# A change to a kernel

A Trainium2 kernel in raw Bass. Each change is traced through the code before it is run; then its result is given, and at the end why.

## The inputs

From the reference program:

~~~python
kernel_name = 'mk_prb_d1_jaxref_r4_b363d1'
_drawn_inputs = setup_inputs
def setup_inputs(seed: int=0):
    np.random.seed(seed)
    _w = jnp.asarray
    def _L0_attn_setup():
        import jax, jax.numpy as jnp
        import numpy as np
        BSZ, L, D, N = (2, 512, 256, 16)
        key = jax.random.key(seed)
        ks = jax.random.split(key, 6)
        x = jax.random.normal(ks[0], (BSZ, L, D), dtype=jnp.float32)
        A = -0.5 - 0.5 * jax.random.uniform(ks[1], (D, N), dtype=jnp.float32)
        s = 1.0 / np.sqrt(D)
        W_delta = jax.random.normal(ks[2], (D, D), dtype=jnp.float32) * s
        delta_bias = jnp.zeros((D,), dtype=jnp.float32)
        W_B = jax.random.normal(ks[3], (D * N, D), dtype=jnp.float32) * s
        W_C = jax.random.normal(ks[4], (D * N, D), dtype=jnp.float32) * s
        return {'x': x, 'A': A, 'W_delta': W_delta, 'delta_bias': delta_bias, 'W_B': W_B, 'W_C': W_C}
    _L0_attn_in = _L0_attn_setup()
    def _L0_ffn_setup():
        import jax, jax.numpy as jnp
        import numpy as np
        E = 8
        K = 2
        D = 256
        P = 1024
        key = jax.random.key(seed)
        ks = jax.random.split(key, 8)
        s = lambda fan_in: 1.0 / np.sqrt(fan_in)
        x = jax.random.normal(ks[0], (2, 512, D), dtype=jnp.float32)
        W1 = jax.random.normal(ks[1], (E, D, P), dtype=jnp.float32) * s(D)
        b1 = jax.random.normal(ks[2], (E, P), dtype=jnp.float32) * 0.01
        W2 = jax.random.normal(ks[3], (E, P, D), dtype=jnp.float32) * s(P)
        b2 = jax.random.normal(ks[4], (E, D), dtype=jnp.float32) * 0.01
        Wr = jax.random.normal(ks[5], (D, E), dtype=jnp.float32) * s(D)
        br = jax.random.normal(ks[6], (E,), dtype=jnp.float32) * 0.01
        return {'x': x, 'W1': W1, 'b1': b1, 'W2': W2, 'b2': b2, 'Wr': Wr, 'br': br}
    _L0_ffn_in = _L0_ffn_setup()
    _d = {'L0_attn_x': _L0_attn_in['x'], 'L0_attn_A': _L0_attn_in['A'], 'L0_attn_W_delta': _L0_attn_in['W_delta'], 'L0_attn_delta_bias': _L0_attn_in['delta_bias'], 'L0_attn_W_B': _L0_attn_in['W_B'], 'L0_attn_W_C': _L0_attn_in['W_C'], 'L0_ffn_W1': _L0_ffn_in['W1'], 'L0_ffn_b1': _L0_ffn_in['b1'], 'L0_ffn_W2': _L0_ffn_in['W2'], 'L0_ffn_b2': _L0_ffn_in['b2'], 'L0_ffn_Wr': _L0_ffn_in['Wr'], 'L0_ffn_br': _L0_ffn_in['br']}
    _x0 = _d['L0_attn_x']
    _d['L0_attn_x'] = jax.random.normal(jax.random.fold_in(jax.random.key(seed), 1), (2, 2048, 256), dtype=_x0.dtype)
    del _x0
    return _d
def setup_inputs(seed=0):
    import zlib
    import numpy as np
    out = dict(_drawn_inputs(seed))
    spreads = {'L0_attn_delta_bias': (0.0, 0.1)}
    factors = {'L0_ffn_b1': 38.052, 'L0_ffn_b2': 25.632, 'L0_ffn_br': 5.714}
    for name, (base, spread) in spreads.items():
        noise = np.random.default_rng([zlib.crc32(name.encode()), seed]).standard_normal(out[name].shape)
        drawn = base * np.exp(spread * noise) if base else spread * noise
        out[name] = jnp.asarray(drawn.astype(out[name].dtype))
    for name, factor in factors.items():
        out[name] = (out[name] * factor).astype(out[name].dtype)
    return out
~~~

## The kernel

This version passes the check below. Parts that the changes do not touch are left out, as marked.

~~~python
from contextlib import ExitStack
import concourse.bass as bass
import concourse.mybir as mybir
from concourse.alu_op_type import AluOpType as ALU
F32 = mybir.dt.float32
F16 = mybir.dt.float16
I32 = mybir.dt.int32
U32 = mybir.dt.uint32
ACT = mybir.ActivationFunctionType
AX = mybir.AxisListType
P = 128
B, L, D = 2, 2048, 256
T = B * L
N = 16
E = 8
F = 1024
KC = D // P
FC = F // P
NT = T // P
CH = 512
CT = CH // P
NCH = T // CH
RCH = L // CH
EPS = 1e-5
WSCALE = 64.0
BT = 256
BS = BT // P
NBLK = 2 * T // BT + E - 1
# ... lines 29 to 31 left out
TILES = KC * N
PIECE = 1024
NPIECE = 4
class Chain:
    def __init__(self, eng, sem):
        self.eng, self.sem, self.n = eng, sem, 0
    def run(self, ins):
        self.n += 1
        ins.then_inc(self.sem, 1)
        self.eng.wait_ge(self.sem, self.n)
def project_z(nc, keep, out, c, done):
    for hf in range(KC):
        k = 0
        for kc in range(KC):
            for a, b in ((0, 0), (0, 1), (1, 0)):
                k += 1
                ins = nc.tensor.matmul(out[hf][:], keep["Wd"][:, a, kc, hf * P:(hf + 1) * P],
                                       keep["xT"][:, bass.ds(c, 1), b, kc, :].squeeze(1),
                                       start=(k == 1), stop=(k == 3 * KC))
    ins.then_inc(done, 1)
def softplus_parts(nc, act, keep, src, z_ready, z_count, chain, chain_at, taken, ln_done):
    act.wait_ge(z_ready, z_count)
    for hf in range(KC):
        bias = keep["dbias"][:, hf:hf + 1]
        nc.scalar.activation(keep["zt"][:, hf], src[hf][:], ACT.Abs, scale=1.0 / WSCALE, bias=bias).then_inc(chain, 1)
        ins = nc.scalar.activation(keep["rel"][:, hf], src[hf][:], ACT.Relu, scale=1.0 / WSCALE, bias=bias)
        if taken is not None:
            ins.then_inc(taken, 1)
    act.wait_ge(chain, chain_at + KC)
    nc.scalar.activation(keep["zt"][:], keep["zt"][:], ACT.Exp, scale=-1.0).then_inc(chain, 1)
    act.wait_ge(chain, chain_at + (KC + 1))
    nc.scalar.activation(keep["zt"][:], keep["zt"][:], ACT.Ln, bias=1.0).then_inc(ln_done, 1)
def prologue(nc, io, keep, banks, ctx):
    def sb(name, shape, dt):
        return ctx.enter_context(nc.sbuf_tensor(name, shape, dt))
    def sem(name):
        return ctx.enter_context(nc.semaphore(name))
    GN = 2
    GW = GN * D
# ... lines 71 to 76 left out
    Wd = keep["Wd"]
# ... lines 78 to 93 left out
    rel, zt, dcur = keep["rel"], keep["zt"], keep["dcur"]
# ... lines 95 to 116 left out
    xt_done = [[sem(f"xt_done{par}{kc}") for kc in range(KC)] for par in range(2)]
# ... lines 118 to 123 left out
    z_chain = sem("z_chain")
# ... lines 125 to 128 left out
    WB = keep["WB"][:].rearrange("p h c n d -> p h c (n d)")
    WC = keep["WC"][:].rearrange("p h c n d -> p h c (n d)")
    xT = keep["xT"]
# ... lines 132 to 139 left out
    before = sb("before", [P, E], F32)
# ... lines 141 to 147 left out
    def xt_at(part, kc, i, par, lo=0, n=CH):
# ... lines 149 to 155 left out
    def _(sp):
# ... lines 157 to 164 left out
        with sp.Fori(0, NG // 2) as i:
            for par in range(2):
                at = i * (2 * GW) + par * GW
                sp.wait_ge(b_lo, i * 2 + (par + 1))
                sp.dma_start(stB[:, par], wb_v[:, :, bass.ds(at, GW)]).then_inc(b_in[par], 16)
                sp.wait_ge(c_lo, i * 2 + (par + 1))
                sp.dma_start(stC[:, par], wc_v[:, :, bass.ds(at, GW)]).then_inc(c_in[par], 16)
        sp.wait_ge(zero_set, 1)
        sp.dma_start(io["xs"].rearrange("(p r) d -> p r d", p=P),
                     zero[:].bitcast(F16).unsqueeze(1).broadcast_to([P, NSLOT // P, 2 * D])).then_inc(
                         keep["zeros_out"], 16)
    @block.gpsimd
    def _(pool):
# ... lines 178 to 202 left out
        def c_low(i):
            for par in range(2):
                pool.wait_ge(c_hi, i * 2 + (par + 1))
                at = i * (2 * GW) + par * GW
# ... lines 207 to 214 left out
        nc.gpsimd.tensor_tensor(dcur[:, 0], rel[:, 0], zt[:, 0], ALU.add).then_inc(delta_ready, 1)
        pool.wait_ge(delta_ready, 1)
    @block.scalar
    def _(act):
        act.wait_ge(small_in, 80)
        nc.scalar.activation(stWd[:], stWd[:], ACT.Copy, scale=WSCALE).then_inc(act_chain, 1)
        nc.scalar.activation(stWr[:], stWr[:], ACT.Copy, scale=WSCALE).then_inc(act_chain, 1)
        act.wait_ge(act_chain, 2)
        nc.scalar.activation(Wd[:, 0], stWd[:], ACT.Copy).then_inc(wd_hi, 1)
        nc.scalar.activation(Wr[:, 0], stWr[:], ACT.Copy).then_inc(wd_hi, 1)
        act.wait_ge(var_ready, 1)
        nc.scalar.activation(std[:], var[:], ACT.Sqrt).then_inc(std_ready, 1)
        def weight_group(i, par):
            at = i * (2 * GW) + par * GW
            act.wait_ge(b_in[par], i * 16 + 16)
            nc.scalar.activation(WB[:, 0, :, bass.ds(at, GW)], stB[:, par], ACT.Copy, scale=WSCALE).then_inc(b_hi, 1)
            act.wait_ge(c_in[par], i * 16 + 16)
            nc.scalar.activation(stC[:, par], stC[:, par], ACT.Copy, scale=WSCALE).then_inc(c_scaled, 1)
            act.wait_ge(c_scaled, i * 2 + (par + 1))
            nc.scalar.activation(WC[:, 0, :, bass.ds(at, GW)], stC[:, par], ACT.Copy).then_inc(c_hi, 1)
        def high_rows(i):
            for par in range(2):
                act.wait_ge(xn_ready, i * 2 + (par + 1))
                nc.scalar.activation(row_at(0, i, par), xcur[:, par], ACT.Copy).then_inc(row_hi, 1)
        def weights_and_copy(i, ahead):
# ... lines 240 to 244 left out
            nc.scalar.activation(xt_at(slice(0, 2), 0, i, 0), turned_parts(0, 0), ACT.Copy).then_inc(xt_done[0][0], 1)
# ... lines 246 to 254 left out
    def _(dve):
        v = nc.vector
        dve.sem_inc(b_lo, 2)
        for par, kc in ((0, 1), (1, 0), (1, 1)):
            dve.sem_inc(xt_done[par][kc], 1)
# ... lines 260 to 286 left out
        v.tensor_tensor(Wd[:, 1], stWd[:], Wd[:, 0], ALU.subtract).then_inc(wd_lo, 1)
        v.tensor_tensor(Wr[:, 1], stWr[:], Wr[:, 0], ALU.subtract).then_inc(wd_lo, 1)
        def normalise(i):
            for par in range(2):
                dve.wait_ge(row_lo, i * 2 + (par + 1))
                for q in range(CT):
                    t = i * (2 * CT) + (par * CT + q)
                    ins = v.tensor_scalar(xcur[:, par, q, :], xall[:, bass.ds(t, 1), :].rearrange("p a b -> p (a b)"),
                                          mean[:, bass.ds(t, 1)], rstd[:, bass.ds(t, 1)],
                                          ALU.subtract, ALU.mult)
                ins.then_inc(xn_ready, 1)
        def weights_and_copy(i, ahead):
            for par in range(2):
                at = i * (2 * GW) + par * GW
                dve.wait_ge(b_hi, i * 2 + (par + 1))
                v.scalar_tensor_tensor(WB[:, 1, :, bass.ds(at, GW)], stB[:, par], WSCALE, WB[:, 0, :, bass.ds(at, GW)],
                                       ALU.mult, ALU.subtract).then_inc(b_lo, 1)
            if ahead:
                normalise(i + 1)
            for par, kc in ((0, 1), (1, 0), (1, 1)):
                dve.wait_ge(xt_ready, i * (2 * KC) + (par * KC + kc + 1))
                v.tensor_scalar(xt_at(slice(0, 2), kc, i, par), turned_parts(par, kc), 1.0, None,
                                ALU.mult).then_inc(xt_done[par][kc], 1)
# ... lines 310 to 313 left out
        dve.wait_ge(sc_ready, NCH)
# ... lines 315 to 334 left out
        last = cs[:, :, NT - 1]
# ... lines 336 to 348 left out
        ch.run(v.tensor_tensor(off[:], off[:], before[:], ALU.subtract))
        ch.run(v.tensor_tensor(cs[:], cs[:], off[:].unsqueeze(2).broadcast_to([P, E, NT]), ALU.add))
        for k, oh in ((0, oh1), (1, oh2)):
            ch.run(v.tensor_tensor(tmp[:], oh[:], cs[:].rearrange("p e i -> p i e"), ALU.mult))
            ch.run(v.tensor_reduce(slotf[:, k, :], tmp[:], AX.X, ALU.add))
        ch.run(v.tensor_copy(keep["slot"][:], slotf[:]))
        ch.run(v.tensor_tensor(cmpe[:], endb[:].unsqueeze(1).broadcast_to([P, NBLK, E]),
                               blk[:].unsqueeze(2).broadcast_to([P, NBLK, E]), ALU.is_le))
        ch.run(v.tensor_reduce(ebf[:], cmpe[:], AX.X, ALU.add))
        ch.run(v.tensor_scalar(keep["eblk"][:], ebf[:], float(E - 1), None, ALU.min))
        dve.wait_ge(gap_exp, 1)
        ch.run(v.tensor_scalar(top[:], keep["w"][:, 1, :], 1.0, None, ALU.add))
        ch.run(v.reciprocal(keep["w"][:, 0, :], top[:]))
        ch.run(v.tensor_tensor(keep["w"][:, 1, :], keep["w"][:, 1, :], keep["w"][:, 0, :], ALU.mult))
    @block.tensor
    def _(pe):
        mm = nc.tensor.matmul
        pe.wait_ge(consts, 3)
        pe.wait_ge(wd_lo, 2)
        with pe.Fori(0, NCH // 2) as i:
            for par in range(2):
# ... lines 370 to 372 left out
                for kc in range(KC):
                    for b in range(2):
                        for q in range(CT):
                            t = bass.ds(i * (2 * CT) + (par * CT + q), 1)
                            ins = nc.tensor.transpose(turned_parts(par, kc)[:, b, q * P:(q + 1) * P],
                                                      rows[:, t, b, kc * P:(kc + 1) * P].squeeze(1), ident16[:])
                    ins.then_inc(xt_ready, 1)
            for par in range(2):
                for done in xt_done[par]:
                    pe.wait_ge(done, i + 2)
                for q in range(CT):
                    n = 0
                    for kc in range(KC):
                        for a, b in ((0, 0), (0, 1), (1, 0), (1, 1)):
                            n += 1
                            ins = mm(banks[6][:, bass.ds(i * (2 * CT * E) + (par * CT + q) * E, E)],
                                     xt_at(a, kc, i, par, q * P, P), Wr[:, b, kc, :],
                                     start=(n == 1), stop=(n == 4 * KC))
                ins.then_inc(sc_ready, 1)
        project_z(nc, keep, banks[4:6], 0, z_ready)
        pe.wait_ge(cnt_ready, 1)
        mm(banks[7][:, 0:E], tri[:], rowc[:], start=True, stop=True)
        mm(banks[7][:, E:2 * E], ones[:], rowc[:], start=True, stop=True).then_inc(cnt_sum, 1)
def expert_of(eng, keep, b):
    return eng.value_load(keep["eblk"][0:1, bass.ds(b, 1)], min_val=0, max_val=E - 1)
# ... lines 398 to 431 stand in the diff
    def sb(name, shape, dt):
# ... lines 433 to 443 stand in the diff
    state = sb("state", [P, TILES], F32)
# ... lines 445 to 457 stand in the diff
    w1 = xflat[:, 0:2048].bitcast(F16).rearrange("p (c h f) -> p c h f", c=KC, h=2)
    w2 = xflat[:, 2048:4096].bitcast(F16).rearrange("p (c h f d) -> p c h f d", c=2, h=2, f=FC // 2)
    h32 = xflat[:, 4096:6144].rearrange("p (f s) -> p f s", f=FC)
    hs = [xflat[:, 6144:8192].bitcast(F16).rearrange("p (a f s) -> p a f s", a=2, f=FC),
          xT[:, 0:2].rearrange("p r a c t -> p (r a c t)").rearrange("p (a f s) -> p a f s", a=2, f=FC)]
    gat = xT[:, 2:6].rearrange("p r a c t -> p (r a c t)").bitcast(F32).rearrange(
        "p (g q k d) -> p g q k d", g=2, q=CT, k=2)
    fb = [xT[:, 6].rearrange("p a c t -> p (a c t)").bitcast(F32).rearrange("p (q d) -> p q d", q=CT),
          stage[:, 3 * PIECE:4 * PIECE].rearrange("p (q d) -> p q d", q=CT)]
    a_ready = sem("a_ready")
    em1_done = sem("em1_done")
    ax_done = sem("ax_done")
    B_ready = sem("B_ready")
    C_ready = sem("C_ready")
    ux_done = sem("ux_done")
    h_done = sem("h_done")
    hc_done = sem("hc_done")
    c_taken = sem("c_taken")
    state_saved = sem("state_saved")
    x32_done = sem("x32_done")
    z_chain = sem("z_chain")
    ln_done = sem("ln_done")
    delta_done = sem("delta_done")
    piece_in = [sem("piece_in0"), sem("piece_in1")]
    piece_out = [sem("piece_out0"), sem("piece_out1")]
    p_scaled = sem("p_scaled")
# ... lines 484 to 491 stand in the diff
    y_out = [sem("y_out0"), sem("y_out1")]
    H_done = sem("H_done")
    gelu_done = sem("gelu_done")
    hi_done = sem("hi_done")
    lo_done = sem("lo_done")
    base_in = sem("base_in")
    base_out = sem("base_out")
    fb_in = [sem("fb_in0"), sem("fb_in1")]
    fb_out = [sem("fb_out0"), sem("fb_out1")]
# ... lines 501 to 507 stand in the diff
        return g // TILES, g % TILES // N, g % N
    def chunk_tokens(c):
        return slice(c * CT, (c + 1) * CT)
# ... lines 511 to 517 stand in the diff
    def _(sp):
        def load_piece(k):
            ex, pc, par = k // NPIECE, k % NPIECE, k % 2
            if k >= 2:
                sp.wait_ge(p_lo, k - 1)
            if pc < KC:
                sp.dma_start(wst[:, par, :], io["W1"][ex, pc * P:(pc + 1) * P, :]).then_inc(piece_in[par], 16)
            else:
                fc = (pc - KC) * (FC // 2)
                sp.dma_start(wst[:, par, :].rearrange("p (c d) -> p c d", d=D),
                             io["W2"][ex, fc * P:(fc + FC // 2) * P, :].rearrange("(c p) d -> p c d", p=P))\
# ... lines 529 to 533 left out
        def load_w1(b):
            ex = expert_of(sp, keep, b)
            if b >= 1:
                sp.wait_ge(H_done, b * PAIRS)
            if b >= 2:
                sp.wait_ge(gelu_done, (b - 1) * FC)
            sp.dma_start(w1, io["wsplit"][bass.ds(ex, 1), :, 0:KC].rearrange("a p c h f -> p (a c) h f"))\
                .then_inc(w1_in, 16)
            sp.dma_start(b1[:, b % 2], io["b1"][bass.ds(ex, 1)].rearrange("a p c -> p (a c)")).then_inc(w1_in, 16)
# ... lines 543 to 568 stand in the diff
            if i == 0:
                sp.wait_ge(C_ready, (NCH - 1) * TILES)
            if i >= 2:
                sp.wait_ge(fb_out[i % 2], i // 2 * 16)
            if i == NCH - 2:
                sp.wait_ge(base_out, (NCH - 1) * 16)
            sp.dma_start(fb[i % 2], io["mid"][:, chunk_tokens(i), :]).then_inc(fb_in[i % 2], 16)
        def store_rows(i):
            sp.wait_ge(row_added, (i + 1) * 2 * CT)
            sp.dma_start(io["out_tok"][:, chunk_tokens(i), :], fb[i % 2]).then_inc(fb_out[i % 2], 16)
        load_piece(0)
        load_piece(1)
        for g in range(TILE_N):
            c, s = divmod(g, TILES)
            if g >= 3 and g % 2 == 1 and (g - 3) // 2 < SPLITS:
                k = (g - 3) // 2
                store_piece(k)
                if k + 2 < SPLITS:
                    load_piece(k + 2)
            if g == 2 * SPLITS + 4:
                for par in range(2):
                    sp.wait_ge(piece_out[par], SPLITS // 2 * 16)
                sp.wait_ge(scattered, 2 * NT * 16)
                load_slots(0)
                load_slots(1)
                load_w1(0)
                load_w2(0)
            if s == 20:
# ... lines 597 to 623 stand in the diff
        sp.wait_ge(fb_out[1], (NCH // 2 - 1) * 16)
        sp.wait_ge(base_out, NCH * 16)
    @block.scalar
    def _(act):
        def exp_tile(g):
            c, hf, n = tile(g)
            if n == 0:
                act.wait_ge(delta_done, c * KC + hf if c else hf)
            if g >= AR:
                act.wait_ge(h_done, g - AR + 1)
            nc.scalar.activation(aexp[:, g % AR], dcur[:, hf, :], ACT.Exp,
# ... lines 635 to 643 stand in the diff
            nc.scalar.activation(state[:, s:s + 1], hb[:, g % HR, CH - 1:CH], ACT.Copy).then_inc(state_saved, 1)
        def scale_piece(k):
            par = k % 2
            act.wait_ge(piece_in[par], (k // 2 + 1) * 16)
            nc.scalar.activation(wst[:, par, :], wst[:, par, :], ACT.Copy, scale=WSCALE).then_inc(p_scaled, 1)
        def high_piece(k):
            par = k % 2
            if k >= 2:
                act.wait_ge(piece_out[par], k // 2 * 16)
            act.wait_ge(p_scaled, k + 1)
            nc.scalar.activation(whl[:, par, 0, :], wst[:, par, :], ACT.Copy).then_inc(p_hi, 1)
# ... lines 655 to 689 stand in the diff
        for g in range(LEAD):
            exp_tile(g)
        for g in range(LEAD - 1):
# ... lines 693 to 704 stand in the diff
                else:
                    high_piece(g // 2)
            if g >= 1 and z_part(g - 1) is not None:
# ... lines 708 to 720 stand in the diff
            if c or hf:
                pool.wait_ge(ax_done, c * TILES + hf * N - N if c == 0 else (c - 1) * TILES + hf * N + N)
            nc.gpsimd.tensor_tensor(x32[:, hf], xT[:, c, 0, hf], xT[:, c, 1, hf], ALU.add).then_inc(x32_done, 1)
# ... lines 724 to 734 stand in the diff
                pool.wait_ge(ln_done, c)
            nc.gpsimd.tensor_tensor(dcur[:, hf], rel[:, hf], zt[:, hf], ALU.add).then_inc(delta_done, 1)
        def low_piece(k):
            par = k % 2
            pool.wait_ge(p_hi, k + 1)
            nc.gpsimd.tensor_tensor(whl[:, par, 1, :], wst[:, par, :], whl[:, par, 0, :],
                                    ALU.subtract).then_inc(p_lo, 1)
        def low_h(b, q):
            fs = slice(q * (FC // 2), (q + 1) * (FC // 2))
            pool.wait_ge(hi_done, b * 2 + q + 1)
            nc.gpsimd.tensor_tensor(hs[b % 2][:, 1, fs, :], h32[:, fs, :], hs[b % 2][:, 0, fs, :],
                                    ALU.subtract).then_inc(lo_done, 1)
        def gather(i, j):
            q, k = j // 2, j % 2
            if j == 0:
                if i == 0:
                    for par in range(2):
                        pool.wait_ge(y_out[par], (NBLK + 1 - par) // 2 * 16)
                if i >= 2:
                    pool.wait_ge(row_added, (i - 1) * 2 * CT)
            t = i * CT + q
# ... lines 756 to 760 left out
        for g in range(TILE_N):
            c, s = divmod(g, TILES)
            times_x(g)
            if s == 2:
                add_delta(c, 1)
            if s == 5:
                restore_x(c, 1)
            if s == 22 and c + 1 < NCH:
# ... lines 769 to 801 stand in the diff
            first = c % RCH == 0
            saved = (c // RCH * (RCH - 1) + c % RCH - 1) * TILES + s + 1
            if g >= HR:
                cp = (g - HR) // TILES
                if cp % RCH != RCH - 1:
# ... lines 807 to 821 stand in the diff
        def acc_op(g):
            c, hf, n = tile(g)
            if n == 0:
                return
# ... lines 826 to 848 stand in the diff
            if j == 0:
                dve.wait_ge(gathered[i % 2], (i // 2 + 1) * 2 * CT * 16)
                if i == NCH - 1:
                    dve.wait_ge(base_in, NCH * 16)
                else:
                    dve.wait_ge(fb_in[i % 2], (i // 2 + 1) * 16)
            t = i * CT + q
            if k == 1:
                dve.wait_ge(row_added, i * 2 * CT + j - CT + 1)
            v.scalar_tensor_tensor(rows[:, q], gat[:, i % 2, q, k], keep["w"][:, k, t:t + 1], rows[:, q],
                                   ALU.mult, ALU.add).then_inc(row_added, 1)
# ... lines 860 to 867 stand in the diff
                ux_op(g + 1)
            scan_op(g)
# ... lines 870 to 883 stand in the diff
    @block.tensor
    def _(pe):
        mm = nc.tensor.matmul
        def project(bank, W, g, done):
            c, hf, n = tile(g)
            k = 0
            for kc in range(KC):
                for a, b in ((0, 0), (0, 1), (1, 0)):
                    k += 1
                    ins = mm(bank[:], W[:, a, kc, n, hf * P:(hf + 1) * P], xT[:, c, b, kc, :],
# ... lines 894 to 975 stand in the diff
                project_z(*z_part(g))
        for half in range(2):
            turn_rows(NCH - 1, half)
def program(nc, io):
    io["xs"] = nc.dram_tensor("xs", [NSLOT, 2 * D], F16).ap()
    io["ys"] = nc.dram_tensor("ys", [NSLOT, D], F32).ap()
    io["mid"] = nc.dram_tensor("mid", [P, NT, D], F32).ap()
    io["wsplit"] = nc.dram_tensor("wsplit", [E, P, NPIECE, 2, PIECE], F16).ap()
    io["x_tok"] = io["x"].rearrange("b (i p) d -> p (b i) d", p=P)
    io["out_tok"] = io["out"].rearrange("b (i p) d -> p (b i) d", p=P)
    with ExitStack() as ctx:
        keep = {}
        def kp(name, shape, dt):
            keep[name] = ctx.enter_context(nc.sbuf_tensor(f"k_{name}", shape, dt))
        kp("WB", [P, 2, KC, N, D], F16)
        kp("WC", [P, 2, KC, N, D], F16)
        kp("xT", [P, NCH, 2, KC, CH], F16)
        kp("Wd", [P, 2, KC, D], F16)
        kp("rel", [P, KC, CH], F32)
        kp("zt", [P, KC, CH], F32)
        kp("dcur", [P, KC, CH], F32)
# ... lines 997 to 1000 left out
        kp("ident16", [P, P], F16)
        kp("zero", [P, D], F32)
        kp("w", [P, 2, NT], F32)
        kp("slot", [P, 2, NT], U32)
        kp("eblk", [P, NBLK], I32)
        kp("x", [P, NT, D], F32)
        keep["rows"] = keep["x"][:].bitcast(F16).rearrange("p t (a d) -> p t a d", a=2)
        keep["zeros_out"] = ctx.enter_context(nc.semaphore("zeros_out"))
        banks = [ctx.enter_context(nc.psum_tensor(f"bank{i}", [P, 512], F32)) for i in range(8)]
        with ExitStack() as c1:
            prologue(nc, io, keep, banks, c1)
        with ExitStack() as c1:
            scan_and_experts(nc, io, keep, banks, c1)
def kernel(**inputs):
# ... lines 1015 to 1018 left out
    arrays = {
# ... lines 1020 to 1023 left out
        "WBT": a["L0_attn_W_B"].reshape(D, N, D).transpose(2, 1, 0).reshape(D, N * D),
# ... lines 1025 to 1040 left out
~~~

## The check

Each version is built for the chip and then run in the instruction-level simulator with its race detector on. The run must end, and the outputs must be finite and agree with the reference within bounds. A version can fail by a data race, a semaphore race, a deadlock, NaN or inf, wrong values, a read of memory that it has not written, or a refusal by the build. The simulator fills memory that was never written with NaN and refuses most reads of bytes that still belong to an earlier tile.

## Change 1, to the kernel above

~~~diff
--- before.py
+++ after.py
@@ -398,34 +398,46 @@
 TILE_N = NCH * TILES
 E0 = 74
 STEP = 4
-F0 = E0 + STEP * NBLK + 3
+E_END = E0 + STEP * NBLK
+F0 = E_END + 4
 SPLITS = E * NPIECE
 def block_at(g, shift):
     b, r = divmod(g - E0 - shift, STEP)
     return b if r == 0 and 0 <= b < NBLK else None
 def turn_block(g):
-    return 0 if g == E0 - 1 else block_at(g, 1 - STEP) if g > E0 else None
-def down_block(g):
-    return block_at(g, 2 + STEP)
+    return 0 if g == E0 - 2 else block_at(g, -STEP) if g >= E0 else None
+def down_part(g):
+    for s in range(BS):
+        b = block_at(g, STEP + 2 + s)
+        if b is not None:
+            return b, s
+    return None
 def z_part(g):
     c, s = divmod(g, TILES)
     return (c + 1, (s - 13) // 4) if s in (13, 17) and c + 1 < NCH else None
 def row_part(g):
     c, s = divmod(g, TILES)
     return (c - 1, (s - 5) // 4) if s in (5, 9) and c >= 1 else None
-def shared_bank_uses():
+def turn_bank_uses():
     order = []
     for g in range(TILE_N):
         if turn_block(g) is not None:
             order.append(("turn", turn_block(g)))
-        if down_block(g) is not None:
-            order.append(("down", down_block(g)))
         if row_part(g) is not None:
             order.append(("row",) + row_part(g))
         if z_part(g) is not None:
             order.append(("z",) + z_part(g))
     order += [("row", NCH - 1, 0), ("row", NCH - 1, 1)]
     return {name: i for i, name in enumerate(order)}
+def tile_banks(always, spare):
+    last, bank, before = {}, [], []
+    for g in range(TILE_N):
+        allowed = always + ([spare] if g < E0 - 2 or g >= E_END else [])
+        pick = min(allowed, key=lambda k: last.get(k, -1))
+        bank.append(pick)
+        before.append(last.get(pick))
+        last[pick] = g
+    return bank, before
 def expert_of(eng, keep, b):
     return eng.value_load(keep["eblk"][0:1, b:b + 1], min_val=0, max_val=E - 1)
 def scan_and_experts(nc, io, keep, banks, ctx):
@@ -433,11 +445,10 @@
         return ctx.enter_context(nc.sbuf_tensor(name, shape, dt))
     def sem(name):
         return ctx.enter_context(nc.semaphore(name))
-    AR, ER, XR, HR, BR, CR = 6, 2, 2, 3, 3, 2
+    AR, MR, HR = 6, 5, 3
     LEAD = AR - 1
     aexp = sb("aexp", [P, AR, CH], F32)
-    em1 = sb("em1", [P, ER, CH], F32)
-    ax = sb("ax", [P, XR, CH], F32)
+    ax = sb("ax", [P, MR, CH], F32)
     hb = sb("hb", [P, HR, CH], F32)
     x32 = sb("x32", [P, KC, CH], F32)
     ysum = sb("ysum", [P, 2, KC, CH], F32)
@@ -445,13 +456,16 @@
     base = sb("base", [P, CT, D], F32)
     stage = sb("stage", [P, 4 * PIECE], F32)
     b1 = sb("b1", [P, 2, FC], F32)
-    Bps, Cps, Hps, Sps = banks[0:3], banks[3:5], banks[5:7], banks[7]
+    xbt1 = sb("xbt1", [P, 2, KC, BT], F16)
+    Hps, Yps, Tps = banks[4:6], banks[6], banks[7]
+    b_bank, b_before = tile_banks([0, 1], 4)
+    c_bank, c_before = tile_banks([2, 3], 5)
     xT, WB, WC, A = keep["xT"], keep["WB"], keep["WC"], keep["A"]
     rel, zt, dcur, xrows = keep["rel"], keep["zt"], keep["dcur"], keep["x"]
     wst = stage[:, 0:2 * PIECE].rearrange("p (r f) -> p r f", r=2)
     whl = stage[:, 2 * PIECE:4 * PIECE].bitcast(F16).rearrange("p (r h f) -> p r h f", r=2, h=2)
     xb = stage[:, 0:PIECE].bitcast(F16).rearrange("p (r s d) -> p r s d", r=2, s=BS)
-    xbt = stage[:, PIECE:PIECE + 512].bitcast(F16).rearrange("p (a c s) -> p a c s", a=2, c=KC)
+    xbt = [stage[:, PIECE:PIECE + 512].bitcast(F16).rearrange("p (a c s) -> p a c s", a=2, c=KC), xbt1[:]]
     b2 = stage[:, PIECE + 512:2 * PIECE].rearrange("p (r d) -> p r d", r=2)
     yo = stage[:, 2 * PIECE:3 * PIECE].rearrange("p (r s d) -> p r s d", r=2, s=BS)
     xflat = xrows[:].rearrange("p t d -> p (t d)")
@@ -484,8 +498,10 @@
     p_hi = sem("p_hi")
     p_lo = sem("p_lo")
     scattered = sem("scattered")
-    shared_made = sem("shared_made")
-    shared_taken = sem("shared_taken")
+    turn_made = sem("turn_made")
+    turn_taken = sem("turn_taken")
+    y_made = sem("y_made")
+    y_taken = sem("y_taken")
     w1_in = sem("w1_in")
     w2_in = sem("w2_in")
     xb_in = [sem("xb_in0"), sem("xb_in1")]
@@ -501,7 +517,7 @@
     gathered = [sem("gathered0"), sem("gathered1")]
     row_added = sem("row_added")
     PAIRS = FC // 2
-    USE = shared_bank_uses()
+    USE = turn_bank_uses()
     ys_v = io["ys"].rearrange("(b s p) d -> p b s d", s=BS, p=P)
     xs_v = io["xs"].rearrange("(b s p) d -> p b s d", s=BS, p=P)
     def tile(g):
@@ -511,7 +527,7 @@
     def products(g):
         return g + 1 - (g // N + 1)
     def finish_part(g):
-        i, r = divmod(g - F0, 3)
+        i, r = divmod(g - F0, 2)
         return (i, r) if 0 <= i < NCH else None
     block = ctx.enter_context(nc.Block())
     @block.sync
@@ -543,26 +559,26 @@
         def load_w2(b):
             ex = expert_of(sp, keep, b)
             if b >= 1:
-                sp.wait_ge(shared_made, USE["down", b - 1] + 1)
+                sp.wait_ge(y_made, b)
             if b >= 2:
-                sp.wait_ge(shared_taken, USE["down", b - 2] + 1)
+                sp.wait_ge(y_taken, b - 1)
             sp.dma_start(w2.rearrange("p c h f d -> p c h (f d)"),
                          io["wsplit"][bass.ds(ex, 1), :, KC:NPIECE].rearrange("a p c h f -> p (a c) h f"))\
                 .then_inc(w2_in, 16)
             sp.dma_start(b2[:, b % 2], io["b2"][bass.ds(ex, 1), :].broadcast_to([P, D])).then_inc(w2_in, 16)
         def load_slots(b):
             if b >= 2:
-                sp.wait_ge(shared_made, USE["turn", b - 2] + 1)
+                sp.wait_ge(turn_made, USE["turn", b - 2] + 1)
             sp.dma_start(xb[:, b % 2], xs_v[:, b]).then_inc(xb_in[b % 2], 16)
         def store_block(b):
-            sp.wait_ge(shared_taken, USE["down", b] + 1)
+            sp.wait_ge(y_taken, b + 1)
             sp.dma_start(ys_v[:, b], yo[:, b % 2]).then_inc(y_out[b % 2], 16)
         def load_base(c):
             if c >= 1:
                 sp.wait_ge(base_out, c * 16)
             sp.dma_start(base[:], io["x_tok"][:, chunk_tokens(c), :]).then_inc(base_in, 16)
         def store_base(c):
-            sp.wait_ge(shared_taken, USE["row", c, 1] + 1)
+            sp.wait_ge(turn_taken, USE["row", c, 1] + 1)
             dst = io["mid"] if c < NCH - 1 else io["out_tok"]
             sp.dma_start(dst[:, chunk_tokens(c), :], base[:]).then_inc(base_out, 16)
         def load_rows(i):
@@ -597,27 +613,26 @@
                 load_base(c)
             if s == 10 and c >= 1:
                 store_base(c - 1)
-            b = block_at(g, 1)
+            b = block_at(g, 2)
             if b is not None and b + 1 < NBLK:
                 load_w1(b + 1)
-            b = block_at(g, 2)
             if b is not None and b + 3 < NBLK:
                 load_slots(b + 3)
-            if b == 0:
-                load_slots(2)
-            b = block_at(g, 3 + STEP)
+            b = block_at(g, STEP + 4)
             if b is not None:
-                store_block(b)
                 if b + 1 < NBLK:
                     load_w2(b + 1)
-            part = finish_part(g)
+                store_block(b)
+            if g == E0:
+                load_slots(2)
+            part = finish_part(g - 6)
+            if part is not None and part[1] == 0 and part[0] < NCH - 1:
+                store_rows(part[0])
+            part = finish_part(g - 2)
             if part is not None and part[1] == 0 and part[0] < NCH - 1:
                 load_rows(part[0])
-            part = finish_part(g - 5)
-            if part is not None and part[1] == 0 and part[0] < NCH - 1:
-                store_rows(part[0])
         for i in range(NCH - 1):
-            if F0 + 3 * i + 5 >= TILE_N:
+            if F0 + 2 * i + 6 >= TILE_N:
                 store_rows(i)
         store_base(NCH - 1)
         sp.wait_ge(fb_out[0], NCH // 2 * 16)
@@ -635,9 +650,9 @@
                                  scale=A[:, hf, n:n + 1]).then_inc(a_ready, 1)
         def less_one(g):
             act.wait_ge(a_ready, g + 1)
-            if g >= ER:
-                act.wait_ge(ax_done, g - ER + 1)
-            nc.scalar.activation(em1[:, g % ER], aexp[:, g % AR], ACT.Copy, bias=-1.0).then_inc(em1_done, 1)
+            if g >= MR:
+                act.wait_ge(ux_done, g - MR + 1)
+            nc.scalar.activation(ax[:, g % MR], aexp[:, g % AR], ACT.Copy, bias=-1.0).then_inc(em1_done, 1)
         def save_state(g):
             act.wait_ge(h_done, g + 1)
             s = g % TILES
@@ -655,35 +670,35 @@
         def take_z(c, hf):
             if hf == 0:
                 act.wait_ge(delta_done, (c - 1) * KC + 1)
-            act.wait_ge(shared_made, USE["z", c, hf] + 1)
+            act.wait_ge(turn_made, USE["z", c, hf] + 1)
             bias = keep["dbias"][:, hf:hf + 1]
-            nc.scalar.activation(zt[:, hf], Sps[:], ACT.Abs, scale=1.0 / WSCALE, bias=bias).then_inc(z_chain, 1)
-            nc.scalar.activation(rel[:, hf], Sps[:], ACT.Relu, scale=1.0 / WSCALE, bias=bias).then_inc(shared_taken, 1)
+            nc.scalar.activation(zt[:, hf], Tps[:], ACT.Abs, scale=1.0 / WSCALE, bias=bias).then_inc(z_chain, 1)
+            nc.scalar.activation(rel[:, hf], Tps[:], ACT.Relu, scale=1.0 / WSCALE, bias=bias).then_inc(turn_taken, 1)
         def softplus(c):
             act.wait_ge(z_chain, (c - 1) * (KC + 1) + KC)
             nc.scalar.activation(zt[:], zt[:], ACT.Exp, scale=-1.0).then_inc(z_chain, 1)
             act.wait_ge(z_chain, c * (KC + 1))
             nc.scalar.activation(zt[:], zt[:], ACT.Ln, bias=1.0).then_inc(ln_done, 1)
         def take_x(b):
-            act.wait_ge(shared_made, USE["turn", b] + 1)
+            act.wait_ge(turn_made, USE["turn", b] + 1)
+            if b >= 2:
+                act.wait_ge(H_done, (b - 1) * PAIRS)
+            nc.scalar.activation(xbt[b % 2].rearrange("p a c s -> p (a c s)"), Tps[:].bitcast(F16),
+                                 ACT.Copy).then_inc(turn_taken, 1)
+        def gelus(b, q):
+            act.wait_ge(w1_in, (b + 1) * 32)
             if b >= 1:
-                act.wait_ge(H_done, b * PAIRS)
-            nc.scalar.activation(xbt.rearrange("p a c s -> p (a c s)"), Sps[:].bitcast(F16),
-                                 ACT.Copy).then_inc(shared_taken, 1)
-        def gelus(b):
-            act.wait_ge(w1_in, (b + 1) * 32)
-            for fc in range(FC):
+                act.wait_ge(lo_done, (b - 1) * 2 + q + 1)
+            for fc in range(q * (FC // 2), (q + 1) * (FC // 2)):
                 if fc % 2 == 0:
                     act.wait_ge(H_done, b * PAIRS + fc // 2 + 1)
-                if fc % (FC // 2) == 0 and b >= 1:
-                    act.wait_ge(lo_done, (b - 1) * 2 + fc // (FC // 2) + 1)
                 nc.scalar.activation(h32[:, fc, :], Hps[fc // 2 % 2][:, fc % 2 * BT:(fc % 2 + 1) * BT],
                                      ACT.Gelu_apprx_tanh, bias=b1[:, b % 2, fc:fc + 1],
                                      scale=1.0 / WSCALE).then_inc(gelu_done, 1)
         def high_h(b, q):
             act.wait_ge(gelu_done, b * FC + (q + 1) * (FC // 2))
             if b >= 2:
-                act.wait_ge(shared_made, USE["down", b - 2] + 1)
+                act.wait_ge(y_made, b - 1)
             fs = slice(q * (FC // 2), (q + 1) * (FC // 2))
             nc.scalar.activation(hs[b % 2][:, 0, fs, :], h32[:, fs, :], ACT.Copy).then_inc(hi_done, 1)
         act.wait_ge(keep["zeros_out"], 16)
@@ -693,12 +708,23 @@
             less_one(g)
         for g in range(TILE_N):
             c, s = divmod(g, TILES)
-            if g + LEAD < TILE_N:
+            first, second = block_at(g, 1), block_at(g, 2)
+            if first is not None:
+                gelus(first, 0)
+                high_h(first, 0)
+            if second is not None:
+                gelus(second, 1)
+                high_h(second, 1)
+                if g - 1 + LEAD < TILE_N:
+                    exp_tile(g - 1 + LEAD)
+            if g >= 1 and (g - 1) // TILES % RCH != RCH - 1:
+                save_state(g - 1)
+            if g >= 1 and turn_block(g - 1) is not None:
+                take_x(turn_block(g - 1))
+            if first is None and g + LEAD < TILE_N:
                 exp_tile(g + LEAD)
             if g + LEAD - 1 < TILE_N:
                 less_one(g + LEAD - 1)
-            if g >= 1 and (g - 1) // TILES % RCH != RCH - 1:
-                save_state(g - 1)
             if g < 2 * SPLITS:
                 if g % 2 == 0:
                     scale_piece(g // 2)
@@ -708,13 +734,6 @@
                 take_z(*z_part(g - 1))
                 if z_part(g - 1)[1] == KC - 1:
                     softplus(c + 1)
-            if g >= 1 and turn_block(g - 1) is not None:
-                take_x(turn_block(g - 1))
-            b = block_at(g, 0)
-            if b is not None:
-                gelus(b)
-                for q in range(2):
-                    high_h(b, q)
     @block.gpsimd
     def _(pool):
         def restore_x(c, hf):
@@ -724,11 +743,9 @@
         def times_x(g):
             c, hf, n = tile(g)
             pool.wait_ge(em1_done, g + 1)
-            if g >= XR:
-                pool.wait_ge(ux_done, g - XR + 1)
             if n == 0:
                 pool.wait_ge(x32_done, c * KC + hf + 1)
-            nc.gpsimd.tensor_tensor(ax[:, g % XR], em1[:, g % ER], x32[:, hf], ALU.mult).then_inc(ax_done, 1)
+            nc.gpsimd.tensor_tensor(ax[:, g % MR], ax[:, g % MR], x32[:, hf], ALU.mult).then_inc(ax_done, 1)
         def add_delta(c, hf):
             pool.wait_ge(a_ready, (c - 1) * TILES + hf * N + N if c else 1)
             if c:
@@ -769,33 +786,33 @@
                 add_delta(c + 1, 0)
             if s == 23 and c + 1 < NCH:
                 restore_x(c + 1, 0)
-            if g >= 3 and g % 2 == 1 and (g - 3) // 2 < SPLITS:
-                low_piece((g - 3) // 2)
+            if g >= 4 and g % 2 == 0 and (g - 4) // 2 < SPLITS:
+                low_piece((g - 4) // 2)
             if g < 2 * NT:
                 i, k = g // 2, g % 2
                 nc.gpsimd.indirect_dma_start(
                     out=io["xs"], out_offset=bass.IndirectOffsetOnAxis(keep["slot"][:, k, i:i + 1], 0),
                     in_=keep["rows"][:, i].rearrange("p a d -> p (a d)"), in_offset=None).then_inc(scattered, 16)
-            b = block_at(g, 3)
-            if b is not None:
-                for q in range(2):
+            for q in range(2):
+                b = block_at(g, 5 + q)
+                if b is not None:
                     low_h(b, q)
-            part = finish_part(g)
+            part = finish_part(g - 3)
             if part is not None:
-                for j in range(part[1] * 3, min(part[1] * 3 + 3, 2 * CT)):
+                for j in range(part[1] * CT, (part[1] + 1) * CT):
                     gather(part[0], j)
-        for g in range(TILE_N, F0 + 3 * NCH):
-            part = finish_part(g)
-            for j in range(part[1] * 3, min(part[1] * 3 + 3, 2 * CT)):
+        for g in range(TILE_N, F0 + 2 * NCH + 3):
+            part = finish_part(g - 3)
+            for j in range(part[1] * CT, (part[1] + 1) * CT):
                 gather(part[0], j)
     @block.vector
     def _(dve):
         v = nc.vector
         def ux_op(g):
-            bank = Bps[g % BR][:]
+            bank = banks[b_bank[g]][:]
             dve.wait_ge(ax_done, g + 1)
             dve.wait_ge(B_ready, g + 1)
-            v.tensor_tensor(bank, ax[:, g % XR], bank, ALU.mult).then_inc(ux_done, 1)
+            v.tensor_tensor(bank, ax[:, g % MR], bank, ALU.mult).then_inc(ux_done, 1)
         def scan_op(g):
             c, s = divmod(g, TILES)
             dve.wait_ge(ux_done, g + 1)
@@ -807,15 +824,15 @@
                     dve.wait_ge(state_saved, (cp // RCH * (RCH - 1) + cp % RCH) * TILES + (g - HR) % TILES + 1)
             if not first:
                 dve.wait_ge(state_saved, saved)
-            v.tensor_tensor_scan(hb[:, g % HR], aexp[:, g % AR], Bps[g % BR][:],
+            v.tensor_tensor_scan(hb[:, g % HR], aexp[:, g % AR], banks[b_bank[g]][:],
                                  0.0 if first else state[:, s:s + 1], ALU.mult, ALU.add).then_inc(h_done, 1)
         def hc_op(g):
             c, hf, n = tile(g)
-            bank = Cps[g % CR][:]
+            bank = banks[c_bank[g]][:]
             dve.wait_ge(C_ready, g + 1)
             dve.wait_ge(h_done, g + 1)
             if n == 0 and c >= 2:
-                dve.wait_ge(shared_made, USE["row", c - 2, 1] + 1)
+                dve.wait_ge(turn_made, USE["row", c - 2, 1] + 1)
             dst, done = (ysum[:, c % 2, hf], c_taken) if n == 0 else (bank, hc_done)
             v.scalar_tensor_tensor(dst, hb[:, g % HR], keep["rA"][:, hf, n:n + 1], bank, ALU.mult,
                                    ALU.mult).then_inc(done, 1)
@@ -826,23 +843,23 @@
             dve.wait_ge(hc_done, products(g))
             dve.wait_ge(c_taken, g)
             dst = ysum[:, c % 2, hf]
-            v.tensor_tensor(dst, dst, Cps[g % CR][:], ALU.add).then_inc(c_taken, 1)
+            v.tensor_tensor(dst, dst, banks[c_bank[g]][:], ALU.add).then_inc(c_taken, 1)
         def take_y(b):
-            dve.wait_ge(shared_made, USE["down", b] + 1)
+            dve.wait_ge(y_made, b + 1)
             if b >= 2:
                 dve.wait_ge(y_out[b % 2], b // 2 * 16)
-            v.scalar_tensor_tensor(yo[:, b % 2], Sps[:].rearrange("p (s d) -> p s d", d=D), 1.0 / WSCALE,
+            v.scalar_tensor_tensor(yo[:, b % 2], Yps[:].rearrange("p (s d) -> p s d", d=D), 1.0 / WSCALE,
                                    b2[:, b % 2].unsqueeze(1).broadcast_to([P, BS, D]), ALU.mult,
-                                   ALU.add).then_inc(shared_taken, 1)
+                                   ALU.add).then_inc(y_taken, 1)
         def add_rows(c, half):
             if half == 0:
                 dve.wait_ge(base_in, (c + 1) * 16)
                 if c == NCH - 1:
                     dve.wait_ge(row_added, NCH * 2 * CT)
-            dve.wait_ge(shared_made, USE["row", c, half] + 1)
+            dve.wait_ge(turn_made, USE["row", c, half] + 1)
             dst = base[:, half * 2:half * 2 + 2].rearrange("p q d -> p (q d)")
-            v.scalar_tensor_tensor(dst, Sps[:], 1.0 / (WSCALE * WSCALE), dst, ALU.mult,
-                                   ALU.add).then_inc(shared_taken, 1)
+            v.scalar_tensor_tensor(dst, Tps[:], 1.0 / (WSCALE * WSCALE), dst, ALU.mult,
+                                   ALU.add).then_inc(turn_taken, 1)
         def add_expert(i, j):
             q, k = j % CT, j // CT
             rows = base if i == NCH - 1 else fb[i % 2]
@@ -860,8 +877,8 @@
         ux_op(0)
         for g in range(TILE_N):
             c, s = divmod(g, TILES)
-            if g >= 1 and down_block(g - 1) is not None:
-                take_y(down_block(g - 1))
+            if block_at(g, STEP + 4) is not None:
+                take_y(block_at(g, STEP + 4))
             if g >= 1 and row_part(g - 1) is not None:
                 add_rows(*row_part(g - 1))
             if g + 1 < TILE_N:
@@ -870,14 +887,14 @@
             if g >= 1:
                 acc_op(g - 1)
             hc_op(g)
-            part = finish_part(g - 3)
+            part = finish_part(g - 4)
             if part is not None:
-                for j in range(part[1] * 3, min(part[1] * 3 + 3, 2 * CT)):
+                for j in range(part[1] * CT, (part[1] + 1) * CT):
                     add_expert(part[0], j)
         acc_op(TILE_N - 1)
-        for g in range(TILE_N, F0 + 3 * NCH + 3):
-            part = finish_part(g - 3)
-            for j in range(part[1] * 3, min(part[1] * 3 + 3, 2 * CT)):
+        for g in range(TILE_N, F0 + 2 * NCH + 4):
+            part = finish_part(g - 4)
+            for j in range(part[1] * CT, (part[1] + 1) * CT):
                 add_expert(part[0], j)
         for half in range(2):
             add_rows(NCH - 1, half)
@@ -894,82 +911,93 @@
                              start=(k == 1), stop=(k == 3 * KC))
             ins.then_inc(done, 1)
         def project_b(g):
-            if g >= BR:
-                pe.wait_ge(h_done, g - BR + 1)
-            project(Bps[g % BR], WB, g, B_ready)
+            if b_before[g] is not None:
+                pe.wait_ge(h_done, b_before[g] + 1)
+            if g >= E_END and b_bank[g] == 4:
+                pe.wait_ge(gelu_done, NBLK * FC)
+            project(banks[b_bank[g]], WB, g, B_ready)
         def project_c(g):
-            if g >= CR:
-                pe.wait_ge(c_taken, g - CR + 1)
-            project(Cps[g % CR], WC, g, C_ready)
-        def shared_free(use):
+            if c_before[g] is not None:
+                pe.wait_ge(c_taken, c_before[g] + 1)
+            if g >= E_END and c_bank[g] == 5:
+                pe.wait_ge(gelu_done, NBLK * FC)
+            project(banks[c_bank[g]], WC, g, C_ready)
+        def turn_free(use):
             if USE[use] >= 1:
-                pe.wait_ge(shared_taken, USE[use])
+                pe.wait_ge(turn_taken, USE[use])
         def turn(b):
             pe.wait_ge(xb_in[b % 2], (b // 2 + 1) * 16)
-            shared_free(("turn", b))
+            turn_free(("turn", b))
             for a in range(2):
                 for kc in range(KC):
                     for s in range(BS):
                         at = (a * KC + kc) * BS + s
-                        ins = nc.tensor.transpose(Sps[:].bitcast(F16)[:, at * P:(at + 1) * P],
+                        ins = nc.tensor.transpose(Tps[:].bitcast(F16)[:, at * P:(at + 1) * P],
                                                   xb[:, b % 2, s, (a * KC + kc) * P:(a * KC + kc + 1) * P],
                                                   keep["ident16"][:])
-            ins.then_inc(shared_made, 1)
-        def hidden(b):
-            pe.wait_ge(shared_taken, USE["turn", b] + 1)
-            pe.wait_ge(w1_in, (b + 1) * 32)
-            for fc in range(FC):
-                if fc % 2 == 0 and (b or fc >= 4):
+            ins.then_inc(turn_made, 1)
+        def hidden(b, q):
+            if q == 0:
+                pe.wait_ge(turn_taken, USE["turn", b] + 1)
+                pe.wait_ge(w1_in, (b + 1) * 32)
+                if b == 0:
+                    pe.wait_ge(h_done, max(g for g in range(E0) if b_bank[g] == 4) + 1)
+                    pe.wait_ge(c_taken, max(g for g in range(E0) if c_bank[g] == 5) + 1)
+            for fc in range(q * (FC // 2), (q + 1) * (FC // 2)):
+                if fc % 2 == 0 and (b or q):
                     pe.wait_ge(gelu_done, b * FC + fc - 2)
                 k = 0
                 for kc in range(KC):
                     for a, c in ((0, 0), (0, 1), (1, 0)):
                         k += 1
                         ins = mm(Hps[fc // 2 % 2][:, fc % 2 * BT:(fc % 2 + 1) * BT], w1[:, kc, a, fc * P:(fc + 1) * P],
-                                 xbt[:, c, kc, :], start=(k == 1), stop=(k == 3 * KC))
+                                 xbt[b % 2][:, c, kc, :], start=(k == 1), stop=(k == 3 * KC))
                 if fc % 2 == 1:
                     ins.then_inc(H_done, 1)
-        def down(b):
-            pe.wait_ge(w2_in, (b + 1) * 32)
-            pe.wait_ge(lo_done, b * 2 + 2)
-            shared_free(("down", b))
-            for s in range(BS):
-                k = 0
-                for fc in range(FC):
-                    for a, c in ((0, 0), (0, 1), (1, 0)):
-                        k += 1
-                        ins = mm(Sps[:, s * D:(s + 1) * D], hs[b % 2][:, a, fc, s * P:(s + 1) * P],
-                                 w2[:, fc // (FC // 2), c, fc % (FC // 2), :], start=(k == 1), stop=(k == 3 * FC))
-            ins.then_inc(shared_made, 1)
+        def down(b, s):
+            if s == 0:
+                pe.wait_ge(w2_in, (b + 1) * 32)
+                pe.wait_ge(lo_done, b * 2 + 2)
+                if b >= 1:
+                    pe.wait_ge(y_taken, b)
+            k = 0
+            for fc in range(FC):
+                for a, c in ((0, 0), (0, 1), (1, 0)):
+                    k += 1
+                    ins = mm(Yps[:, s * D:(s + 1) * D], hs[b % 2][:, a, fc, s * P:(s + 1) * P],
+                             w2[:, fc // (FC // 2), c, fc % (FC // 2), :], start=(k == 1), stop=(k == 3 * FC))
+            if s == BS - 1:
+                ins.then_inc(y_made, 1)
         def project_z(c, hf):
-            shared_free(("z", c, hf))
+            turn_free(("z", c, hf))
             k = 0
             for kc in range(KC):
                 for a, b in ((0, 0), (0, 1), (1, 0)):
                     k += 1
-                    ins = mm(Sps[:], keep["Wd"][:, a, kc, hf * P:(hf + 1) * P], xT[:, c, b, kc, :],
+                    ins = mm(Tps[:], keep["Wd"][:, a, kc, hf * P:(hf + 1) * P], xT[:, c, b, kc, :],
                              start=(k == 1), stop=(k == 3 * KC))
-            ins.then_inc(shared_made, 1)
+            ins.then_inc(turn_made, 1)
         def turn_rows(c, half):
             pe.wait_ge(c_taken, (c + 1) * TILES)
-            shared_free(("row", c, half))
+            turn_free(("row", c, half))
             for q in range(2):
                 for hf in range(KC):
                     t = (half * 2 + q) * P
-                    ins = nc.tensor.transpose(Sps[:, q * D + hf * P:q * D + (hf + 1) * P],
+                    ins = nc.tensor.transpose(Tps[:, q * D + hf * P:q * D + (hf + 1) * P],
                                               ysum[:, c % 2, hf, t:t + P], keep["ident"][:])
-            ins.then_inc(shared_made, 1)
+            ins.then_inc(turn_made, 1)
         project_b(0)
         for g in range(TILE_N):
             if g + 1 < TILE_N:
                 project_b(g + 1)
             project_c(g)
-            if block_at(g, 0) is not None:
-                hidden(block_at(g, 0))
+            for q in range(2):
+                if block_at(g, q) is not None:
+                    hidden(block_at(g, q), q)
             if turn_block(g) is not None:
                 turn(turn_block(g))
-            if down_block(g) is not None:
-                down(down_block(g))
+            if down_part(g) is not None:
+                down(*down_part(g))
             if row_part(g) is not None:
                 turn_rows(*row_part(g))
             if z_part(g) is not None:
~~~

### Trace

1. The hunks, in the diff's order.
 - Constants: `E_END` = 230, `F0` = 234. `turn_block`, `down_part` and `turn_bank_uses` are re-timed; `tile_banks` is new.
 - Allocation: `em1` goes, `ax` grows to 5 slots, `xbt1` is added. H takes banks 4 and 5, Y bank 6, T bank 7; B gets 0, 1 (+4) and C gets 2, 3 (+5).
 - Semaphores: `shared_*` splits into `turn_*` and `y_*`. `finish_part` has period 2.
 - SP: waits renamed; loads and stores move.
 - ACT: `less_one` writes `ax`; `take_x`, `gelus` and the loop order change.
 - Pool: in-place `times_x`; `low_piece`, `low_h` and `gather` move.
 - DVE: bank tables, `Yps`, `Tps`, moved `take_y` and `add_expert`.
 - PE: bank waits, and `hidden` and `down` split in two.

2. Space. `xT`, `WB`, `WC` and `x` take 131072 B; `Wd` 2048; `rel`, `zt` and `dcur` 12288; `ident16`, `zero`, `w`, `slot` and `eblk` 256+1024+256+256+156 = 1948. Lines 997 to 1000 are left out; the uses of `A`, `rA`, `dbias` and `ident` suggest about 776 B. That makes 148132. The scan adds 12288 (`aexp`) + 10240 (`ax`) + 6144 (`hb`) + 4096 (`x32`) + 8192 (`ysum`) + 128 + 4096 + 16384 + 64 + 2048 (`xbt1`) = 63680. The total is 211812. The Trainium skill's SBUF page gives about 208 KiB usable, 212992 B. About 1.1 KiB remains, so it fits on these sizes, with a thin margin because of the unseen lines.

3. Bank tables. For g < 72, B cycles 0, 1, 4, so tile 71 has bank 4, 70 has 1 and 69 has 0. At 72 the choice is {0, 1}: bank 0 with before 69; 73 gets bank 1 with before 70; 74 gets bank 0 with before 72. C does the same with 2, 3, 5. Can `hidden(0,0)` overwrite bank 4 or 5 in use? It waits `h_done` 72 and `c_taken` 72, the last readers of tile 71. At 230 bank 4 returns (last 71), and `pe.wait_ge(gelu_done, NBLK * FC)` covers the ACT reads. A middle trip, g = 100, waits for tile 98. Every bank reuse has its wait, as the PSUM page's bank × quadrant collision rule demands.

4. H banks inside the blocks. `hidden(b,0)`, fc = 0, waits `gelu_done` 8b-2, so fc 4 and 5 of the previous block (bank 4) are read; fc = 2 waits 8b, covering fc 6 and 7; fc = 4 waits 8b+2. For b = 0, q = 0 there is no earlier gelu. Closed.

5. Y bank. `down(b,0)` waits `y_taken` b and `y_made` follows part 1. Does the second part's `start` spoil columns 0:256? The page says `first_mm` clears bits, not data, and the first group has ended. The values stay.

6. T bank. PE issues turn, row, z in one g, and `turn_bank_uses` appends in that order. Each use waits `turn_taken` >= its index, so ACT and DVE increments are serial; no count can be met by another increment. Turns fall at even g, rows and z at odd g.

7. `ax` in place. `less_one(g)` waits `ux_done` g-4, so the multiply of tile g-5 has read the slot. The first five fills use slots 0 to 4. `times_x` waits `em1_done` g+1 and `ux_op` waits `ax_done` g+1. The removed Pool wait on `ux_done` is carried by the ACT wait. `aexp` reuse on `h_done` still implies that `less_one` ended, through `em1_done`, `ax_done` and `ux_done`.

8. ACT order. At g = 75 `first` = 0 and exp(80) is skipped; `less_one(79)` uses an exp issued at 74. At 76 exp(80) and exp(81) run, then `less_one(80)`. The last pair is 227 and 228, so no exp is lost and `a_ready` stays in order.

9. `xbt`. `take_x(b)` waits `H_done` 4(b-1), which means `hidden(b-2)` finished with that slot. `xbt[0]` in `stage` follows `xb_in`, issued after both `piece_out` waits. `xbt1` is written before its first read through `turn_taken`.

10. Deadlock, around block b. ACT 75+4b waits PE 74+4b and Pool 75+4b (`low_h(b-1,0)`). Pool there needs `em1` from ACT 71+4b. PE 74+4b needs DVE at 73+4b, whose scan of tile 73+4b needs the state saved at ACT 71+4b. ACT 76+4b waits PE 75+4b, which waits gelus from ACT 75+4b and `h_done` of tile 74+4b; that scan needs ACT 72+4b. `down(b,0)` at PE 80+4b waits Pool 80+4b, whose `em1` comes from ACT 76+4b. `take_y(b)` at DVE 82+4b waits PE 81+4b, which needs DVE no later than 80+4b. Every edge goes back to earlier work; no cycle.

11. SP. `load_w1(b+1)` at 76+4b waits PE 75+4b; `hidden(b+1,0)` needs it at 78+4b. `load_slots(b+3)` waits turn b+1 at PE 74+4b; `load_slots(2)` at 74 precedes `load_slots(3)` at 76. `load_w2(b+1)` waits `y_made` b+1, then `store_block(b)` waits `y_taken` b+1; `down(b+1,0)` comes at 84+4b. The `b2` slot waits `y_taken` of block b-1. The cumulative w1 and w2 counts are consumed before each next load.

12. `hs`. `high_h(b)` waits `y_made` b-1, so `down(b-2)` has read the slot; `low_h` follows `hi_done`, and `gelus` waits `lo_done` before `h32` is rewritten, each half separately.

13. Finish. `gather(i)` runs at 237+2i and 238+2i, `add_expert` at 238+2i and 239+2i, the last at 253 < 256, so the tail ranges are empty. Eight rows, j 0-3 then 4-7, are complete. `store_rows(i)` at 240+2i precedes `load_rows(i+2)` in the same g; store 6 is at 252. `load_rows(6)` at 248 needs `store_base(6)`, issued at 234. `gather(0)` waits all stores; block 38 is stored at 234.

14. Pieces. `low_piece(k)` moves to 4+2k; the load of piece k+2 at SP 3+2k waits for it, and `scale_piece(k+2)` comes at ACT 4+2k, while Pool 4+2k needs `em1` from ACT 2k. The last is at 66, before the SP step at 68.

15. No fault follows from the printed lines. The riskiest new access is the write of H into the lent banks 4 and 5, closed by the `h_done`/`c_taken` waits at b = 0 and the `gelu_done` wait after `E_END`. The remaining doubt is the 1.1 KiB of space. The forecast is a pass.

Verdict before the run: it passes the check (chance of passing: 87 in 100).

### Result

The version passed the check. It also gave the right result on a Trainium2 chip.

## Why change 1 passed

A near version deadlocked:

~~~text
DeadlockException: Deadlock detected!
simulate(): machine quiescent with 22 timeline(s) still parked — deadlock:
  core 0 I-10890: parked on SemWait { wait: SyncWait { sync_type: semaphore, id: 178, ant_name: Some("fb_in0"), wait_mode: sem_ge_imm, wait_value: Some(32), wait_reg: None }, receive_overhead_ns: 7 }
  core 0 I-19244: parked on SemWait { wait: SyncWait { sync_type: semaphore, id: 146, ant_name: Some("h_done"), wait_mode: sem_ge_imm, wait_value: Some(244), wait_reg: None }, receive_overhead_ns: 29 }
[cut]
~~~

From that version to this one:

~~~diff
--- before.py
+++ after.py
@@ -626,10 +626,10 @@
             if g == E0:
                 load_slots(2)
-            part = finish_part(g)
-            if part is not None and part[1] == 0 and part[0] < NCH - 1:
-                load_rows(part[0])
             part = finish_part(g - 6)
             if part is not None and part[1] == 0 and part[0] < NCH - 1:
                 store_rows(part[0])
+            part = finish_part(g - 2)
+            if part is not None and part[1] == 0 and part[0] < NCH - 1:
+                load_rows(part[0])
         for i in range(NCH - 1):
             if F0 + 2 * i + 6 >= TILE_N:
~~~

The place most easily broken is the SP queue's reuse of the two `fb` slots. `load_rows(i)` waits `fb_out[i % 2]`, which `store_rows(i - 2)` raises, and SP issues both. With `F0` = 234 and period 2, `finish_part(g - 6)` puts `store_rows(i)` at g = 240+2i; `finish_part(g - 2)` puts `load_rows(i)` at 236+2i. So `store_rows(0)` and `load_rows(2)` share g = 240, and the store comes first in the code.

The near version used `finish_part(g)` for the load, placed ahead of the store. `load_rows(2)` then stood at g = 238, waiting `fb_out0` >= 16, while `store_rows(0)` stood at 240 behind it on the same queue. The message fits: `fb_in0` >= 32 is the wait of `add_expert` for i = 2, which needs exactly that unissued load. The wait `h_done` >= 244 is likely a follower on ACT or PE: DVE parks in trip 242 after 243 scans.

The rule comes from the code: a wait placed on one queue before the instruction that leads to its increment can never be met. The store's own wait, `row_added` >= 8, is met by DVE in trips 238 and 239, before any need of the second load. The other new risk, H in banks 4 and 5, is closed by the `h_done`, `c_taken` and `gelu_done` waits.

The trace in hindsight. The forecast was right. Step 13 decided it: it put `store_rows(i)` at 240+2i ahead of `load_rows(i+2)` in the same g, which is the order that the near version lacked, although step 15 ranked the H banks as the riskiest place. Step 2 rested partly on left-out lines, about 776 B taken from the uses of `A`, `rA`, `dbias` and `ident`; the build settles that doubt about space. The chip result was right as well.

To carry over. When a change re-times loads and stores that share rotating slots on one issuing queue, compute the trip of each load and of the store that frees its slot, and where the trips coincide check which comes first in the code.
